# A change to a kernel

A Trainium2 kernel in raw Bass. Each change is traced through the code before it is run; then its result is given, and at the end why.

## The inputs

From the reference program:

~~~python
kernel_name = 'mk_conv_preact_d2_conv_nchw256_r4_c53013'
~~~

The reference program's inputs, by name, type and shape:

~~~text
x: float32 [4, 64, 24, 24]
L0_conv_w_off: float32 [18, 64, 3, 3]
L0_conv_b_off: float32 [18]
L0_conv_w_def: float32 [64, 64, 3, 3]
L0_conv_b_def: float32 [64]
L1_conv_w_off: float32 [27, 64, 3, 3]
L1_conv_b_off: float32 [27]
L1_conv_w: float32 [64, 64, 3, 3]
L1_conv_b: float32 [64]
L1_conv_gamma: float32 [64]
L1_conv_beta: float32 [64]
~~~

## The kernel

This version passes the check below. Parts that the changes do not touch are left out, as marked.

~~~python
from contextlib import ExitStack
import numpy as np
import concourse.bass as bass
from concourse import mybir
F32, F16, I32 = mybir.dt.float32, mybir.dt.float16, mybir.dt.int32
ALU = mybir.AluOpType
ACT = mybir.ActivationFunctionType
AX = mybir.AxisListType
B, C, H, W = 4, 64, 24, 24
HW = H * W
TAPS = 9
LAYERS = 2
PAIRS = B // 2
STAGES = LAYERS * PAIRS
HALF = HW // 2
PADW = W + 2
BANK = 512
GN_EPS = 1e-5
ROWS = 5
REACH = 2
SPAN = ROWS * W
BLOCKS = -(-H // ROWS)
# ... lines 23 to 32 stand in the diff
WINDOWS = THIRD + 2
# ... lines 34 to 39 stand in the diff
def taps_of(w):
    rows = [ky for ky in range(3) if 0 <= w - ky < THIRD]
    return 3 * rows[0], 3 * rows[-1] + 3
CHUNK_WINDOWS = [(0, 8, 1, 9), (2, 3), (4, 5), (6, 7)]
# ... lines 44 to 54 stand in the diff
        put(g, "y", (m, j))
        if m >= PAIRS:
            put(g, "mask", (m, j))
# ... lines 58 to 64 stand in the diff
            put(g, "stats", m)
# ... lines 66 to 84 stand in the diff
    put(g + 2, "final out", 0)
    return at
PLAN = plan()
PE_JOBS = ("norm", "xt", "flag", "y", "mask", "final mean", "final var")
def t_jobs():
    jobs, ends = {}, []
    def add(name, arg):
        if name in PE_JOBS or (name == "conv" and arg[1] == 0):
            jobs[name, arg] = len(jobs)
    for part in head():
        add(*part)
    for g, parts in PLAN.items():
        for part in parts:
            add(*part)
        if g % 27 == 26:
            ends.append(len(jobs))
    for part in (("final mean", 1), ("final var", 1)):
# ... lines 102 to 127 stand in the diff
    same = at[:, None] // 2 == at[None, :] // 2
    ident = np.eye(128, dtype=np.float32)
    pair = np.where(same, 0.5, 0).astype(np.float32)
# ... lines 131 to 141 stand in the diff
    with ctx:
        def sb(name, shape, dt=F32):
            return ctx.enter_context(nc.sbuf_tensor(name, shape, dt))
        def sem(name):
            return ctx.enter_context(nc.semaphore(name))
        x_l = sb("x_l", [128, PAIRS, HW])
        x_mid = sb("x_mid", [128, PAIRS, HW])
        xn = sb("xn", [128, HW])
        xpad = sb("xpad", [128, PADW * PADW])
        xpad_v = xpad[:, :].rearrange("p (h w) -> p h w", h=PADW)
# ... lines 152 to 171 stand in the diff
        gsq = sb("gsq", [128, STAGES])
        gvar = sb("gvar", [128, STAGES])
        rstd = sb("rstd", [128, STAGES])
        minus_half = sb("minus_half", [128, 1])
        warm = sb("warm", [128, 1])
# ... lines 177 to 187 stand in the diff
        yu = sb("yu", [YROWS, 2 * UPX])
        ym = sb("ym", [YROWS, 2 * UPX])
        yh = sb("yh", [YROWS, 2 * UPX], F16)
        ytent = [sb(f"ytent{i}", [YROWS, 2, UPX], F16) for i in range(2)]
        xa = sb("xa", [SPAN, XA_BUFS, 2 * UPX])
        s = [sb(f"s{i}", [SPAN, WINDOWS + THIRD, SLOT]) for i in range(2)]
        val = [sb(f"val{i}", [128, WINDOWS, SLOT]) for i in range(2)]
        zeros = sb("zeros", [1, HALF], F16)
# ... lines 196 to 202 stand in the diff
        ib = ctx.enter_context(nc.psum_tensor("ib", [128, 2, BANK], F32))
        xb = ctx.enter_context(nc.psum_tensor("xb", [128, 2, BANK], F32))
        vb = ctx.enter_context(nc.psum_tensor("vb", [128, 2, BANK], F32))
        ob = ctx.enter_context(nc.psum_tensor("ob", [128, 2, BANK], F32))
        sums, tb = ob[:, 0, :], ob[:, 1, :]
        x_here = [sem(f"x_here{p}") for p in range(PAIRS)]
        wo_here = [sem(f"wo_here{l}") for l in range(LAYERS)]
        wd_here = [sem(f"wd_here{l}") for l in range(LAYERS)]
        vec_here, soon_here, late_here, full_here = sem("vec_here"), sem("soon_here"), sem("late_here"), sem("full_here")
        pos_const = sem("pos_const")
        cleared, warmed = sem("cleared"), sem("warmed")
        t_full, t_free = sem("t_full"), sem("t_free")
        dve_c = sem("dve_c")
        stats_ready, gvar_ready, rstd_ready = sem("stats_ready"), sem("gvar_ready"), sem("rstd_ready")
# ... lines 217 to 224 stand in the diff
        vb_full, val_ready = sem("vb_full"), sem("val_ready")
        sums_full, sums_taken = sem("sums_full"), sem("sums_taken")
        fin_stats, fin_var, fin_rstd, fin_ready = sem("fin_stats"), sem("fin_var"), sem("fin_rstd"), sem("fin_ready")
        relu_ready, res_ready, stored = sem("relu_ready"), sem("res_ready"), sem("stored")
        g_act, g_dve, g_pe, g_sum, g_out = ([sem(f"{n}{m}") for m in range(STAGES)]
                                            for n in ("g_act", "g_dve", "g_pe", "g_sum", "g_out"))
        block = ctx.enter_context(nc.Block())
        def where(m):
            return m // PAIRS, m % PAIRS
        def wait_full(eng, name, arg):
            eng.wait_ge(t_full, JOB[name, arg] + 1)
# ... lines 236 to 249 stand in the diff
        def far(eng, m):
            eng.wait_ge(flag_ready, m + 1)
            return eng.value_load(flag[0:1, m:m + 1], min_val=0, max_val=1) != 0
        @block.sync
        def _(sp):
            def pair_of(a, p):
                return a[2 * p:2 * p + 2].rearrange("i c f -> (i c) f")
# ... lines 257 to 278 stand in the diff
                    n = SPAN - W * r
                    a, b = blk[m % 2], shifted[m % 2]
# ... lines 281 to 299 stand in the diff
            sp.wait_ge(stored, 16 * PAIRS)
# ... lines 301 to 309 stand in the diff
                nc.gpsimd.tensor_tensor(rstd[:, m:m + 1], gvar[:, m:m + 1], minus_half[:, :], ALU.pow)\
                    .then_inc(rstd_ready, 1)
# ... lines 312 to 324 stand in the diff
                    part[name](a)
            for g, parts in PLAN.items():
                clamp(g)
                for name, a in parts:
                    if name in part:
                        part[name](a)
            final_var(1)
        @block.scalar
        def _(act):
            act.dma_start(full[:, :], c_full).then_inc(full_here, 16)
            act.dma_start(vec[:, :], vecs).then_inc(vec_here, 16)
            act.wait_ge(cleared, 1)
            nc.scalar.activation(warm[:, :], minus_half[:, :], ACT.Sigmoid).then_inc(warmed, 1)
            act.wait_ge(vec_here, 16)
            def transposed(a):
                m, i = a
                wait_full(act, "xt", a)
                if i:
                    nc.scalar.activation(blk[m % 2][0:HW - 4 * SPAN, 4, :], tb[0:HW - 4 * SPAN, 0:128], ACT.Copy)\
                        .then_inc(t_free, 1)
                else:
                    nc.scalar.activation(blk[m % 2][:, 0:4, :], tb[0:SPAN, :].rearrange("q (j c) -> q j c", j=4),
                                         ACT.Copy).then_inc(t_free, 1)
# ... lines 348 to 370 stand in the diff
            def rows(a):
                m, j = a
                n = 3 * m + j
                wait_full(act, "y", a)
                if n:
                    act.wait_ge(yu_ready, n)
                nc.scalar.activation(ya[:, :], tb[0:YROWS, 0:2 * UPX], ACT.Abs).then_inc(t_free, 1)
            def y_high(a):
# ... lines 379 to 381 left out
                    act.wait_ge(ytent_ready, n)
                if m < PAIRS:
                    act.wait_ge(yu_ready, n + 1)
                else:
# ... lines 386 to 392 stand in the diff
                        act.wait_ge(s_ready, n - XA_BUFS + 1)
                    nc.scalar.activation(xa[:, n % XA_BUFS, :], xb[0:SPAN, n % 2, 0:2 * UPX], ACT.Abs)\
                        .then_inc(xa_ready, 1)
            def values(g):
# ... lines 397 to 405 left out
                d = val[u % 2]
                if c:
                    nc.scalar.activation(d[:, 2 * c:2 * c + 2, :], v, ACT.Copy).then_inc(val_ready, 1)
                else:
                    nc.scalar.activation(d[:, 0:2, 0:6 * W], v[:, :, 0:6 * W], ACT.Copy).then_inc(val_ready, 1)
                    nc.scalar.activation(d[:, THIRD:THIRD + 2, 3 * W:SLOT], v[:, :, 3 * W:SLOT], ACT.Copy)\
                        .then_inc(val_ready, 1)
            def sums_out(u):
                m, j = divmod(u, 3)
                l, p = where(m)
                if l:
                    act.wait_ge(sums_full, u + 1)
                    nc.scalar.activation(y[:, p, UPX * j:UPX * (j + 1)], sums[:, 0:UPX], ACT.Identity, bias=b_def[l])\
                        .then_inc(sums_taken, 1)
            def general(m):
                l, p = where(m)
                na, nd, np_ = g_steps(l)
# ... lines 423 to 431 stand in the diff
                        act.wait_ge(g_pe[m], np_ * k + np1 * i + 2)
                        nc.scalar.activation(halves(g_xt[:, :]), xb[0:SPAN, :, 0:HALF], ACT.Abs).then_inc(g_act[m], 1)
                        for j in range(BLOCKS):
                            act.wait_ge(g_pe[m], np_ * k + np1 * i + 3 + l + 2 * j)
                            if i or j:
                                act.wait_ge(g_dve[m], nd * k + (nd // 2) * i + 1 + l + 2 * j)
                            nc.scalar.activation(halves(g_yt[:, :]), ib[0:SPAN, :, 0:HALF], ACT.Abs,
                                                 bias=vec[0:SPAN, 7 + j:8 + j]).then_inc(g_act[m], 1)
                        act.wait_ge(g_pe[m], np_ * k + np1 * i + 2 + l + 2 * BLOCKS)
                        r = slice(64 * i, 64 * i + 64)
                        nc.scalar.activation(halves(g_v[r, :]), vb[r, :, 0:HALF], ACT.Copy).then_inc(g_act[m], 1)
                if l:
                    act.wait_ge(g_pe[m], np_ * TAPS + 1)
                    nc.scalar.activation(halves(y[:, p, :]), ob[:, :, 0:HALF], ACT.Identity, bias=b_def[l])\
                        .then_inc(g_out[m], 1)
                act.wait_ge(g_out[m], 1)
            def final_out(p):
# ... lines 449 to 455 stand in the diff
            for g, parts in PLAN.items():
                column_distances(g)
                values(g)
                if g >= 0 and g % TAPS == TAPS - 1:
                    sums_out(g // TAPS)
                for name, a in parts:
                    if name in part:
                        part[name](a)
# ... lines 464 to 466 left out
            final_out(1)
        @block.vector
        def _(dve):
            count = [0]
            def then(ins):
                count[0] += 1
                ins.then_inc(dve_c, 1)
                dve.wait_ge(dve_c, count[0])
            def stats(m):
                dve.wait_ge(x_here[m], 16)
                for i in range(3):
                    nc.vector.bn_stats(bn[:, m, i, :], x_l[:, m, UPX * i:UPX * (i + 1)]).then_inc(dve_c, 1)
                    count[0] += 1
            def aggr(m):
                dve.wait_ge(dve_c, count[0])
                nc.vector.bn_aggr(chan[:, m, :], bn[:, m, :, :]).then_inc(stats_ready, 1)
            def norm(m):
                wait_full(dve, "norm", m)
                nc.vector.tensor_copy(group[:, m, :], tb[:, 0:3]).then_inc(t_free, 1)
                wait_taken(dve, "norm", m)
                then(nc.vector.tensor_tensor(gsq[:, m:m + 1], group[:, m, 2:3], group[:, m, 2:3], ALU.mult))
                nc.vector.tensor_scalar(gvar[:, m:m + 1], group[:, m, 1:2], gsq[:, m:m + 1], GN_EPS, ALU.add, ALU.add)\
                    .then_inc(gvar_ready, 1)
            def source(m):
                return (x_mid if m >= PAIRS else x_l)[:, m % PAIRS, :]
            def normed(m):
                dve.wait_ge(rstd_ready, m + 1)
                if m:
                    dve.wait_ge(xpad_ready, m)
                    wait_full(dve, "xt", (m - 1, 1))
# ... lines 497 to 512 stand in the diff
            def find_far(m):
                wait_full(dve, "flag", m)
                v = tb[0:1, 0:128].rearrange("p (a k d) -> p a k d", a=4, k=16)[:, :, 0:TAPS, 0]
                nc.vector.tensor_reduce(oall[:, m:m + 1], v, axis=AX.XY, op=ALU.max).then_inc(t_free, 1)
                wait_taken(dve, "flag", m)
                nc.vector.tensor_scalar(flag[:, m:m + 1], oall[:, m:m + 1], float(REACH), None, ALU.is_gt)\
                    .then_inc(flag_ready, 1)
            def rows(a):
                m, j = a
                n = 3 * m + j
                wait_taken(dve, "y", a)
                if n:
                    dve.wait_ge(ytent_ready, n)
                    dve.wait_ge(yh_ready, n)
                nc.vector.tensor_scalar(yu[:, :], ya[:, :], 1.0, 1.0, ALU.min, ALU.subtract).then_inc(yu_ready, 1)
            def masked(a):
                m, j = a
                wait_full(dve, "mask", a)
                dve.wait_ge(yu_ready, 3 * m + j + 1)
                nc.vector.tensor_tensor(ym[:, :], tb[0:YROWS, 0:2 * UPX], yu[:, :], ALU.mult).then_inc(t_free, 1)
            def y_low(a):
# ... lines 534 to 536 left out
                if n >= 2:
                    dve.wait_ge(ib_full, TAPS * (n - 1))
                d = ytent[n % 2][:, :, :].rearrange("p i c -> p (i c)")
                nc.vector.tensor_tensor(d, (yu if m < PAIRS else ym)[:, :], yh[:, :], ALU.subtract).then_inc(ytent_ready, 1)
            def sampling(g):
                if at := sampled(g):
                    n, u, k = at
# ... lines 544 to 546 left out
                    dve.wait_ge(ib_full, n + 1)
                    nc.vector.scalar_tensor_tensor(
                        out=s[u % 2][:, k // 3:k // 3 + 2 * THIRD, W * k:W * (k + 1)],
                        in0=xa[:, n % XA_BUFS, :].rearrange("q (r c) -> q r c", c=W), scalar=1.0,
                        in1=ib[0:SPAN, n % 2, 0:2 * UPX].rearrange("q (r c) -> q r c", c=W),
                        op0=ALU.subtract, op1=ALU.mult).then_inc(s_ready, 1)
# ... lines 553 to 560 left out
            def summed_stats(u):
# ... lines 562 to 566 left out
                nc.vector.bn_stats(bn[:, PAIRS + m, j, :], v).then_inc(dve_c, 1)
                count[0] += 1
            def general(m):
# ... lines 570 to 572 left out
                with dve.Fori(0, TAPS) as k:
                    for i in range(2):
# ... lines 575 to 577 left out
                        nc.vector.tensor_scalar(g_xt[:, :], g_xt[:, :], 1.0, 1.0, ALU.min, ALU.subtract).then_inc(g_dve[m], 1)
# ... lines 579 to 583 left out
                        for j in range(BLOCKS):
                            dve.wait_ge(g_act[m], na * k + na1 * i + 2 + j)
                            dve.wait_ge(g_dve[m], done + 1 + l + 2 * j)
                            nc.vector.tensor_scalar(g_yt[:, :], g_yt[:, :], 1.0, 1.0, ALU.min, ALU.subtract).then_inc(g_dve[m], 1)
# ... lines 588 to 591 left out
                if not l:
                    dve.wait_ge(g_pe[m], np_ * TAPS + 1)
                    nc.vector.scalar_tensor_tensor(out=halves(x_mid[:, p, :]), in0=ob[:, :, 0:HALF], scalar=b_def[0],
# ... lines 595 to 597 left out
                for j in range(3):
                    nc.vector.bn_stats(bn[:, PAIRS + m, j, :], v[:, UPX * j:UPX * (j + 1)]).then_inc(g_out[m], 1)
                dve.wait_ge(g_out[m], 4)
            def final_mean(p):
                dve.wait_ge(dve_c, count[0])
                nc.vector.bn_aggr(fin[:, p, 0:2], bn[:, 2 * PAIRS + p, :, :]).then_inc(fin_stats, 1)
                wait_full(dve, "final mean", p)
                nc.vector.tensor_copy(fin[:, p, 2:4], tb[:, 0:2]).then_inc(t_free, 1)
                wait_taken(dve, "final mean", p)
                then(nc.vector.tensor_tensor(fin[:, p, 4:5], fin[:, p, 0:1], fin[:, p, 2:3], ALU.subtract))
                nc.vector.tensor_tensor(fin[:, p, 5:6], fin[:, p, 4:5], fin[:, p, 4:5], ALU.mult).then_inc(fin_stats, 1)
            def final_var(p):
                wait_full(dve, "final var", p)
                nc.vector.tensor_scalar(fin[:, p, 4:5], tb[:, 0:1], fin[:, p, 3:4], GN_EPS, ALU.add, ALU.add)\
                    .then_inc(t_free, 1)
                wait_taken(dve, "final var", p)
                dve.sem_inc(fin_var, 1)
                dve.wait_ge(fin_rstd, p + 1)
                then(nc.vector.tensor_scalar(fin[:, p, 6:7], fin[:, p, 5:6], gamma, None, ALU.mult))
                then(nc.vector.tensor_tensor(fin[:, p, 4:5], fin[:, p, 2:3], fin[:, p, 6:7], ALU.mult))
                nc.vector.tensor_scalar(fin[:, p, 7:8], fin[:, p, 4:5], -1.0, beta, ALU.mult, ALU.add).then_inc(fin_ready, 1)
# ... lines 619 to 625 stand in the diff
            for name, a in head():
                if name in part:
                    part[name](a)
            for g, parts in PLAN.items():
# ... lines 630 to 633 left out
                for name, a in parts:
                    if name in part:
                        part[name](a)
# ... lines 637 to 640 left out
            final_var(1)
            final_out(1)
        @block.tensor
        def _(pe):
            mm = nc.tensor.matmul
            def take(name, arg):
                if JOB[name, arg]:
                    pe.wait_ge(t_free, JOB[name, arg])
            def norm(m):
                pe.wait_ge(stats_ready, m + 1)
                take("norm", m)
                mm(tb[:, 0:2], pair_m, chan[:, m, :], start=True, stop=True)
                mm(tb[:, 2:3], diff_m, chan[:, m, 0:1], start=True, stop=True).then_inc(t_full, 1)
            def transposes(a):
                m, i = a
                pe.wait_ge(xn_ready, m + 1)
                take("xt", a)
                for j in range(4, BLOCKS) if i else range(4):
                    n = min(ROWS, H - ROWS * j)
                    last = nc.tensor.transpose(tb[0:W * n, 128 * (j % 4):128 * (j % 4) + 128],
# ... lines 661 to 678 stand in the diff
                take("flag", m)
                nc.tensor.transpose(tb[0:1, 0:128], omax[:, m:m + 1], ident).then_inc(t_full, 1)
            def rows(a):
# ... lines 682 to 712 stand in the diff
                    return
                m, j = divmod(u, 3)
                c = CHUNK_AT[k]
                n = CHUNKS * u + c
                if c == 0:
                    wait_taken(pe, "xt", (m, 1))
# ... lines 719 to 723 left out
                for w in CHUNK_WINDOWS[c]:
                    at, r = divmod(first(THIRD * j - 1 + w), ROWS)
                    a, b = taps_of(w)
                    x_t = shifted[m % 2][:, at, r - 1, :] if r else blk[m % 2][:, at, :]
                    for i in range(2):
                        last = mm(vb[64 * i:64 * i + 64, n % 2, SLOT * (w % 2) + W * a:SLOT * (w % 2) + W * b],
                                  x_t[:, 64 * i:64 * i + 64], s[u % 2][:, THIRD * i + w, W * a:W * b],
                                  start=True, stop=True)
                last.then_inc(vb_full, 1)
            def weighted(g):
# ... lines 734 to 736 left out
                l, p = where(u // 3)
                for t in W_AT[k]:
                    if t == 0:
                        pe.wait_ge(wd_here[l], 32)
# ... lines 741 to 748 stand in the diff
                for h in range(2):
                    mm(ob[:, h, 0:HALF], zeros[0:1, 0:128], zeros[0:1, 0:HALF], start=True, stop=False,
                       skip_group_check=True)
# ... lines 752 to 761 stand in the diff
                with pe.Fori(0, TAPS) as k:
                    pe.wait_ge(g_sum[m], 4 * k + 4)
                    for i in range(2):
# ... lines 765 to 786 stand in the diff
                                last = mm(vb[64 * i:64 * i + 64, h, 0:HALF], blk[m % 2][0:q, j, 64 * i:64 * i + 64],
                                          g_s[0:q, HALF * h:HALF * (h + 1)], start=j == 0, stop=j == BLOCKS - 1,
                                          skip_group_check=True)
                            last.then_inc(g_pe[m], 1)
                        pe.wait_ge(g_act[m], na * k + na1 * (i + 1))
                    for h in range(2):
                        last = mm(ob[:, h, 0:HALF], g_w[:, :], g_v[:, HALF * h:HALF * (h + 1)], start=False, stop=False,
                                  skip_group_check=True)
                    last.then_inc(g_pe[m], 1)
                pe.wait_ge(g_out[m], 1)
            def final_mean(p):
                pe.wait_ge(fin_stats, 2 * p + 1)
                take("final mean", p)
                mm(tb[:, 0:2], block_m, fin[:, p, 0:2], start=True, stop=True).then_inc(t_full, 1)
            def final_var(p):
                pe.wait_ge(fin_stats, 2 * p + 2)
                take("final var", p)
                mm(tb[:, 0:1], block_m, fin[:, p, 5:6], start=True, stop=True).then_inc(t_full, 1)
            part = {"norm": norm, "xt": transposes, "conv": conv, "flag": largest_offset, "y": rows, "mask": mask_rows,
                    "final mean": final_mean, "final var": final_var}
            pe.wait_ge(full_here, 16)
            for name, a in head():
                if name in part:
                    part[name](a)
            for g, parts in PLAN.items():
# ... lines 812 to 814 left out
                for name, a in parts:
                    if name in part:
                        part[name](a)
# ... lines 818 to 821 left out
            final_var(1)
def kernel(x, L0_conv_w_off, L0_conv_b_off, L0_conv_w_def, L0_conv_b_def,
# ... lines 824 to 826 left out
    def off_rows(a):
        a = np.asarray(a)
        return np.tile(np.pad(a, (0, 32 - a.shape[0])), 4)
# ... lines 830 to 840 left out
    soon, late, full, cols, pos = constants()
# ... lines 842 to 856 left out
~~~

## The check

Each version is built for the chip and then run in the instruction-level simulator with its race detector on. The run must end, and the outputs must be finite and agree with the reference within bounds. A version can fail by a data race, a semaphore race, a deadlock, NaN or inf, wrong values, a read of memory that it has not written, or a refusal by the build. The simulator fills memory that was never written with NaN and refuses most reads of bytes that still belong to an earlier tile. The race detector takes semaphore waits and drains, with what follows from them, as order. Queue order serves between TensorE's matmuls and transposes, except in the row-tile case below; on another engine it does not order a compute instruction's write after an earlier compute instruction's read, whatever the distance. It also counts as data races, when nothing orders them, two engines on one PSUM bank and 32-partition quadrant, reads included; two matmuls from different row tiles of one tiling mode into one bank and quadrant; and two Pool instructions in which different Q7 cores both read or both write the same 16 partitions, the cores being counted from each operand's start partition. A wait on an engine's compute instruction covers its earlier compute instructions. Most reads of SBUF or PSUM bytes last written under another tensor's name are refused, padding included.

## Change 1, to the kernel above

~~~diff
--- before.py
+++ after.py
@@ -23,10 +23,12 @@
 BIG = 32.0
 OFF = 27
 NOFF = 2 * TAPS
-LO, PX, BY, PY, ONE, MHI = 18, 36, 37, 40, 41, 42
-MLO = MHI + TAPS
-KL = (MHI, MLO + TAPS)
-YROWS = 2 * TAPS * ROWS
+OFF_LANES = 68
+PX, BY, ONE, LO, PY = 27, 28, 31, 32, 59
+MLO = 64
+MASK_LANES = MLO + OFF
+YLO = 64
+YROWS = 2 * YLO
 THIRD = 8
 UNITS = STAGES * 3
 UPX = THIRD * W
@@ -34,6 +36,7 @@
 SLOT = TAPS * W
 CHUNKS = 4
 AHEAD = 2
+X_AHEAD = 3
 XA_BUFS = 4
 def first(t):
     return min(max(t - REACH, 0), H - ROWS)
@@ -44,11 +47,10 @@
 CHUNK_AT = {0: 0, 1: 1, 2: 2, 3: 3}
 W_AT = {5: (0, 1), 6: (2, 3), 7: (4, 5), 8: (6, 7, 8)}
 def head():
-    return [("stats", 0), ("aggr", 0), ("norm", 0), ("normed", 0), ("conv", (0, 0)), ("conv", (0, 1)),
-            ("conv", (0, 2)), ("offsets", 0), ("split", 0), ("xt", (0, 0)), ("xt", (0, 1)),
-            ("largest", 0), ("flag", 0), ("y", (0, 0)), ("y high", (0, 0)), ("y low", (0, 0))]
+    return [("stats", 0), ("aggr", 0), ("norm", 0), ("normed", 0), ("conv", (0, 0, 9)), ("offsets", 0), ("split", 0),
+            ("y", (0, 0)), ("y high", (0, 0)), ("y low", (0, 0)), ("xt", (0, 0)), ("xt", (0, 1)), ("largest", 0), ("flag", 0)]
 def plan():
-    at = {g: [] for g in range(-TAPS - AHEAD, UNITS * TAPS)}
+    at = {g: [] for g in range(-TAPS - X_AHEAD, UNITS * TAPS)}
     def put(g, name, arg):
         at[g].append((name, arg))
     def rows(m, j, g):
@@ -58,7 +60,7 @@
         put(g + 1, "y high", (m, j))
         put(g + 1, "y low", (m, j))
     for j in (1, 2):
-        rows(0, j, -14 + 9 * j)
+        rows(0, j, -15 + 9 * j)
     for m in range(1, STAGES):
         g = 27 * (m - 1)
         if m < PAIRS:
@@ -66,19 +68,19 @@
         put(g, "aggr", m)
         put(g + 1, "norm", m)
         put(g + 2, "normed", m)
-        put(g + 3, "xt", (m, 0))
-        put(g + 4, "xt", (m, 1))
         for i in range(3):
-            put(g + 5 + i, "conv", (m, i))
-        put(g + 7, "offsets", m)
-        put(g + 8, "split", m)
+            put(g + 3 + i, "conv", (m, 3 * i, 3 * i + 3))
+        put(g + 5, "offsets", m)
+        put(g + 6, "split", m)
         if m >= PAIRS:
-            put(g + 8, "sigmoid", m)
-            put(g + 9, "mask low", m)
-        put(g + 9, "largest", m)
-        put(g + 10, "flag", m)
+            put(g + 6, "sigmoid", m)
+            put(g + 7, "mask split", m)
+        put(g + 8, "largest", m)
+        put(g + 9, "flag", m)
+        put(g + 14, "xt", (m, 0))
+        put(g + 15, "xt", (m, 1))
         for j in range(3):
-            rows(m, j, g + 13 + 9 * j)
+            rows(m, j, g + 12 + 9 * j)
     g = 27 * (STAGES - 1)
     put(g, "final mean", 0)
     put(g + 1, "final var", 0)
@@ -102,26 +104,29 @@
         add(*part)
     return jobs, ends
 JOB, JOBS_BY = t_jobs()
+def conv_of(m):
+    return m, 0, 3 if m else TAPS
 def constants():
     q_row, q_col = np.arange(SPAN) // W, np.arange(SPAN) % W
-    ex = np.zeros((128, TAPS, SPAN), np.float16)
-    ef = np.zeros((128, TAPS, SPAN), np.float16)
-    em = np.zeros((128, TAPS, SPAN), np.float16)
-    sel = np.zeros((128, TAPS, SPAN), np.float16)
-    ey = np.zeros((128, 2, TAPS, ROWS), np.float16)
-    my = np.zeros((128, 2, TAPS, ROWS), np.float16)
+    ex = np.zeros((128, TAPS, 128), np.float16)
+    ef = np.zeros((128, TAPS, 128), np.float16)
+    em = np.zeros((128, TAPS, 128), np.float16)
+    sel = np.zeros((128, TAPS, 128), np.float16)
+    ey = np.zeros((128, 2, YLO), np.float16)
+    my = np.zeros((128, 2, YLO), np.float16)
     for k in range(TAPS):
-        ex[[2 * k + 1, LO + 2 * k + 1, PX], k] = 1
-        ex[ONE, k] = k % 3 - 1 - q_col
-        ef[[2 * k, LO + 2 * k, PY], k] = 1
-        ef[ONE, k] = k // 3 - 1 - q_row
-        em[[MHI + k, MLO + k], k] = 1
-        ey[[2 * k, LO + 2 * k, BY + k // 3], :, k] = 1
-        ey[ONE, :, k] = -np.arange(ROWS)
-        my[[MHI + k, MLO + k], :, k] = 1
+        rows = slice(ROWS * k, ROWS * (k + 1))
+        ex[[2 * k + 1, LO + 2 * k + 1, PX], k, 0:SPAN] = 1
+        ex[ONE, k, 0:SPAN] = k % 3 - 1 - q_col
+        ef[[2 * k, LO + 2 * k, PY], k, 0:SPAN] = 1
+        ef[ONE, k, 0:SPAN] = k // 3 - 1 - q_row
+        em[[NOFF + k, MLO + NOFF + k], k, 0:SPAN] = 1
+        ey[[2 * k, LO + 2 * k, BY + k // 3], :, rows] = 1
+        ey[ONE, :, rows] = -np.arange(ROWS)
+        my[[NOFF + k, MLO + NOFF + k], :, rows] = 1
         for part in range(2):
             for i in range(ROWS):
-                sel[(part * TAPS + k) * ROWS + i, k, q_row == i] = 1
+                sel[part * YLO + k * ROWS + i, k, 0:SPAN] = q_row == i
     soon = np.concatenate([a.reshape(128, -1) for a in (ey, my, ex, sel)], 1)
     late = np.concatenate([a.reshape(128, -1) for a in (ef, em)], 1)
     at = np.arange(128)
@@ -131,11 +136,11 @@
     diff = np.where(same, -0.5, 0).astype(np.float32) + ident
     block = np.where(at[:, None] // C == at[None, :] // C, 1 / C, 0).astype(np.float32)
     full = np.concatenate([ident, pair, diff, block], 1)
-    low = (at >= TAPS * ROWS).astype(np.float32)
+    low = (at >= YLO).astype(np.float32)
     cols = np.concatenate([low[:, None], np.tile(-ROWS * np.arange(BLOCKS, dtype=np.float32), (128, 1))], 1)
     p = np.arange(HW)
     r = p // W
-    pos = np.stack([p % W] + [r + ky - 1 - np.clip(r + ky - 1 - REACH, 0, H - ROWS) for ky in range(3)] + [r, np.ones(HW)])
+    pos = np.stack([p % W] + [r + ky - 1 - np.clip(r + ky - 1 - REACH, 0, H - ROWS) for ky in range(3)] + [np.ones(HW), r])
     return soon, late, full, cols, np.repeat(pos.astype(np.float16)[:, None], 2, 1)
 def build(nc, x, w_off, w_def, vecs, c_soon, c_late, c_full, c_pos, out):
     ctx = ExitStack()
@@ -152,20 +157,20 @@
         w_o = [sb(f"w_o{l}", [128, TAPS, 64]) for l in range(LAYERS)]
         w_d = [sb(f"w_d{l}", [128, TAPS, 128]) for l in range(LAYERS)]
         vec = sb("vec", [128, 12])
-        soon = sb("soon", [128, 2 * YROWS + 2 * TAPS * SPAN], F16)
-        late = sb("late", [128, 2 * TAPS * SPAN], F16)
+        soon = sb("soon", [128, 2 * YROWS + 2 * TAPS * 128], F16)
+        late = sb("late", [128, 2 * TAPS * 128], F16)
         full = sb("full", [128, 4 * 128])
         b_off = [vec[:, l:l + 1] for l in range(LAYERS)]
         b_def = [vec[:, 2 + l:3 + l] for l in range(LAYERS)]
         gamma, beta = vec[:, 4:5], vec[:, 5:6]
         low_y = vec[0:YROWS, 6:7]
         ident, pair_m, diff_m, block_m = (full[:, 128 * i:128 * (i + 1)] for i in range(4))
-        def tables(v, n):
-            return v.rearrange("p (k q) -> p k q", k=TAPS)[:, :, 0:n]
+        def tables(v):
+            return v.rearrange("p (k q) -> p k q", k=TAPS)
         ey, my = soon[:, 0:YROWS], soon[:, YROWS:2 * YROWS]
-        ex = tables(soon[:, 2 * YROWS:2 * YROWS + TAPS * SPAN], SPAN)
-        sel = tables(soon[:, 2 * YROWS + TAPS * SPAN:], SPAN)
-        ef, em = tables(late[:, 0:TAPS * SPAN], SPAN), tables(late[:, TAPS * SPAN:], SPAN)
+        ex = tables(soon[:, 2 * YROWS:2 * YROWS + TAPS * 128])
+        sel = tables(soon[:, 2 * YROWS + TAPS * 128:])
+        ef, em = tables(late[:, 0:TAPS * 128]), tables(late[:, TAPS * 128:])
         bn = sb("bn", [128, STAGES + PAIRS, 3, 6])
         chan = sb("chan", [128, STAGES, 2])
         group = sb("group", [128, STAGES, 3])
@@ -177,11 +182,12 @@
         off = sb("off", [128, HALF])
         off_c = sb("off_c", [128, HALF])
         sig = sb("sig", [128, HALF])
-        off_h, off_l, sig_h, sig_l = (sb(n, [128, HALF], F16) for n in ("off_h", "off_l", "sig_h", "sig_l"))
+        off_h, sig_h = (sb(n, [128, HALF], F16) for n in ("off_h", "sig_h"))
         omax = sb("omax", [128, STAGES])
         oall = sb("oall", [1, STAGES])
         flag = sb("flag", [1, STAGES], I32)
-        pos = [sb(f"pos{i}", [KL[1], 2, HW], F16) for i in range(2)]
+        pos = [sb(f"pos{i}", [OFF_LANES, 2, HW], F16) for i in range(2)]
+        msk = [sb(f"msk{i}", [MASK_LANES, 2, HW], F16) for i in range(2)]
         blk = [sb(f"blk{i}", [SPAN, BLOCKS, 128]) for i in range(2)]
         shifted = [sb(f"shifted{i}", [SPAN, BLOCKS - 1, ROWS - 1, 128]) for i in range(2)]
         ya = sb("ya", [YROWS, 2 * UPX])
@@ -196,7 +202,7 @@
         y = sb("y", [128, PAIRS, HW])
         fin = sb("fin", [128, PAIRS, 8])
         res = sb("res", [128, PAIRS, HW])
-        g_ex, g_ef, g_em = (sb(n, [KL[1], SPAN], F16) for n in ("g_ex", "g_ef", "g_em"))
+        g_ex, g_ef, g_em = (sb(n, [128, 128], F16) for n in ("g_ex", "g_ef", "g_em"))
         g_w = sb("g_w", [128, 128])
         g_xt, g_yt, g_s = (sb(n, [SPAN, HW]) for n in ("g_xt", "g_yt", "g_s"))
         g_v = sb("g_v", [128, HW])
@@ -217,8 +223,8 @@
         xn_ready, xpad_ready = sem("xn_ready"), sem("xpad_ready")
         shifted_here = [sem(f"shifted_here{i}") for i in range(2)]
         off_ready, omax_ready, flag_ready = sem("off_ready"), sem("omax_ready"), sem("flag_ready")
-        sig_ready, mask_ready = sem("sig_ready"), sem("mask_ready")
-        pos_here = [sem(f"pos_here{i}") for i in range(2)]
+        pos_high, pos_low = sem("pos_high"), sem("pos_low")
+        sig_ready, mask_high, mask_low = sem("sig_ready"), sem("mask_high"), sem("mask_low")
         yu_ready, yh_ready, ytent_ready = sem("yu_ready"), sem("yh_ready"), sem("ytent_ready")
         xb_full, ib_full = sem("xb_full"), sem("ib_full")
         xa_ready, xu_ready, s_ready = sem("xa_ready"), sem("xu_ready"), sem("s_ready")
@@ -236,14 +242,19 @@
         def wait_taken(eng, name, arg):
             eng.wait_ge(t_free, JOB[name, arg] + 1)
         def pos_wait(eng, m):
-            dmas = 8 if m < PAIRS else 8 + 16
-            eng.wait_ge(pos_here[m % 2], 16 * dmas)
+            eng.wait_ge(pos_high, 4 * (m + 1))
+            eng.wait_ge(pos_low, 4 * (m + 1))
+        def quarters(tile, m):
+            for h in range(2):
+                for i in range(2):
+                    r = 64 * h + 32 * i
+                    yield tile[r:r + OFF, :], i, slice(HALF * h, HALF * (h + 1))
         def shifted_wait(eng, m):
             eng.wait_ge(shifted_here[m % 2], 16 * 8 * (m // 2 + 1))
         def halves(v):
             return v.rearrange("p (h c) -> p h c", h=2)
-        def sampled(g):
-            n = g + TAPS + AHEAD
+        def sampled(g, ahead=AHEAD):
+            n = g + TAPS + ahead
             return (n, n // TAPS, n % TAPS) if 0 <= n < UNITS * TAPS else None
         def g_steps(l):
             return 2 * (1 + BLOCKS + 1), 2 * (1 + l + 2 * BLOCKS), 2 * (1 + l + 2 * BLOCKS) + 1
@@ -257,22 +268,18 @@
             sp.dma_start(x_l[:, 0, :], pair_of(x, 0)).then_inc(x_here[0], 16)
             sp.dma_start(w_o[0][:, :, :], w_off[0]).then_inc(wo_here[0], 16)
             sp.dma_start(soon[:, :], c_soon).then_inc(soon_here, 16)
+            sp.wait_ge(cleared, 3)
             for i in range(2):
-                sp.dma_start(pos[i][PX:MHI, :, :], c_pos).then_inc(pos_const, 16)
+                sp.dma_start(pos[i][PX:ONE + 1, :, :], c_pos[0:5]).then_inc(pos_const, 16)
+                sp.dma_start(pos[i][PY:PY + 1, :, :], c_pos[5:6]).then_inc(pos_const, 16)
             sp.dma_start(x_l[:, 1, :], pair_of(x, 1)).then_inc(x_here[1], 16)
-            sp.wait_ge(cleared, 4)
+            sp.wait_ge(cleared, 6)
             for l in range(LAYERS):
                 for i in range(2):
                     sp.dma_start(w_d[l][64 * i:64 * i + 64, :, 64 * i:64 * i + 64], w_def[l]).then_inc(wd_here[l], 16)
                 if l == 0:
                     sp.dma_start(w_o[1][:, :, :], w_off[1]).then_inc(wo_here[1], 16)
             sp.dma_start(late[:, :], c_late).then_inc(late_here, 16)
-            def lanes(m, tile, at, n, lane):
-                for h in range(2):
-                    for i in range(2):
-                        r = 64 * h + 32 * i + at
-                        sp.dma_start(pos[m % 2][lane:lane + n, i, HALF * h:HALF * (h + 1)], tile[r:r + n, :])\
-                            .then_inc(pos_here[m % 2], 16)
             def shifts(m):
                 wait_taken(sp, "xt", (m, 1))
                 for r in range(1, ROWS):
@@ -281,19 +288,7 @@
                     sp.dma_start(b[0:n, :, r - 1, :], a[W * r:SPAN, 0:BLOCKS - 1, :]).then_inc(shifted_here[m % 2], 16)
                     sp.dma_start(b[n:SPAN, :, r - 1, :], a[0:W * r, 1:BLOCKS, :]).then_inc(shifted_here[m % 2], 16)
             for m in range(STAGES):
-                if m:
-                    shifts(m)
-                sp.wait_ge(off_ready, 2 * m + 1)
-                lanes(m, off_h, 0, NOFF, 0)
-                sp.wait_ge(off_ready, 2 * m + 2)
-                lanes(m, off_l, 0, NOFF, LO)
-                if m >= PAIRS:
-                    sp.wait_ge(sig_ready, 2 * (m - PAIRS) + 2)
-                    lanes(m, sig_h, NOFF, TAPS, MHI)
-                    sp.wait_ge(mask_ready, m - PAIRS + 1)
-                    lanes(m, sig_l, NOFF, TAPS, MLO)
-                if not m:
-                    shifts(m)
+                shifts(m)
             for p in range(PAIRS):
                 sp.wait_ge(res_ready, p + 1)
                 sp.dma_start(pair_of(out, p), res[:, p, :]).then_inc(stored, 16)
@@ -301,9 +296,13 @@
         @block.gpsimd
         def _(pool):
             nc.gpsimd.memset(minus_half[:, :], -0.5).then_inc(cleared, 1)
+            for i in range(2):
+                nc.gpsimd.memset(pos[i][:, :, :].bitcast(F32), 0.0).then_inc(cleared, 1)
             nc.gpsimd.memset(xpad[:, :], 0.0).then_inc(cleared, 1)
             for l in range(LAYERS):
                 nc.gpsimd.memset(w_d[l][:, :, :], 0.0).then_inc(cleared, 1)
+            for i in range(2):
+                nc.gpsimd.memset(msk[i][:, :, :].bitcast(F32), 0.0).then_inc(cleared, 1)
             nc.gpsimd.memset(zeros[:, :], 0.0).then_inc(cleared, 1)
             def norm(m):
                 pool.wait_ge(gvar_ready, m + 1)
@@ -312,13 +311,19 @@
             def final_var(p):
                 pool.wait_ge(fin_var, p + 1)
                 nc.gpsimd.tensor_tensor(fin[:, p, 5:6], fin[:, p, 4:5], minus_half[:, :], ALU.pow).then_inc(fin_rstd, 1)
+            def mask_split(m):
+                n = m - PAIRS
+                pool.wait_ge(cleared, 8)
+                pool.wait_ge(sig_ready, 2 * n + 2)
+                for v, i, c in quarters(sig_h, m):
+                    nc.gpsimd.tensor_copy(msk[m % 2][0:OFF, i, c], v).then_inc(mask_high, 1)
             def clamp(g):
-                if at := sampled(g):
+                if at := sampled(g, X_AHEAD):
                     n = at[0]
                     pool.wait_ge(xa_ready, n + 1)
                     v = xa[:, n % XA_BUFS, :]
                     nc.gpsimd.tensor_scalar(v, v, 1.0, 0.0, ALU.min, ALU.max).then_inc(xu_ready, 1)
-            part = {"norm": norm, "final var": final_var}
+            part = {"norm": norm, "mask split": mask_split, "final var": final_var}
             pool.wait_ge(cleared, 1)
             for name, a in head():
                 if name in part:
@@ -348,23 +353,31 @@
             def normed(m):
                 act.wait_ge(xn_ready, m + 1)
                 if m:
-                    wait_full(act, "conv", (m - 1, 0))
+                    wait_full(act, "conv", conv_of(m - 1))
                 else:
-                    act.wait_ge(cleared, 2)
+                    act.wait_ge(cleared, 4)
                 nc.scalar.activation(xpad_v[:, 1:H + 1, 1:W + 1], xn[:, :].rearrange("p (h w) -> p h w", h=H), ACT.Copy)\
                     .then_inc(xpad_ready, 1)
             def offsets(m):
                 l, p = where(m)
-                wait_full(act, "conv", (m, 0))
+                wait_full(act, "conv", conv_of(m))
                 if m:
-                    act.wait_ge(off_ready, 2 * m)
+                    act.wait_ge(pos_low, 4 * m)
                     act.wait_ge(omax_ready, m)
+                if m > PAIRS:
+                    act.wait_ge(mask_low, 4 * (m - PAIRS))
                 nc.scalar.activation(off[:, :], tb[:, 0:HALF], ACT.Identity, bias=b_off[l]).then_inc(t_free, 1)
+            def split(m):
+                act.wait_ge(cleared, 3)
+                act.wait_ge(off_ready, 2 * m + 1)
+                for v, i, c in quarters(off_h, m):
+                    nc.scalar.activation(pos[m % 2][0:OFF, i, c], v, ACT.Copy).then_inc(pos_high, 1)
             def sigmoid(m):
                 n = m - PAIRS
-                wait_taken(act, "conv", (m, 0))
+                wait_taken(act, "conv", conv_of(m))
                 if n:
-                    act.wait_ge(mask_ready, n)
+                    act.wait_ge(mask_low, 4 * n)
+                    act.wait_ge(mask_high, 4 * n)
                 nc.scalar.activation(sig[:, :], off[:, :], ACT.Sigmoid).then_inc(sig_ready, 1)
                 act.wait_ge(sig_ready, 2 * n + 1)
                 nc.scalar.activation(sig_h[:, :], sig[:, :], ACT.Copy).then_inc(sig_ready, 1)
@@ -386,7 +399,7 @@
                     wait_taken(act, "mask", a)
                 nc.scalar.activation(yh[:, :], (yu if m < PAIRS else ym)[:, :], ACT.Identity, scale=low_y).then_inc(yh_ready, 1)
             def column_distances(g):
-                if at := sampled(g):
+                if at := sampled(g, X_AHEAD):
                     n = at[0]
                     act.wait_ge(xb_full, n + 1)
                     if n >= XA_BUFS:
@@ -423,9 +436,9 @@
                 act.wait_ge(late_here, 16)
                 with act.Fori(0, TAPS) as k:
                     act.wait_ge(g_pe[m], np_ * k + 1)
-                    nc.scalar.activation(g_ex[0:KL[l], :], ex[0:KL[l], bass.ds(k, 1), :], ACT.Copy).then_inc(g_sum[m], 1)
-                    nc.scalar.activation(g_ef[0:KL[l], :], ef[0:KL[l], bass.ds(k, 1), :], ACT.Copy).then_inc(g_sum[m], 1)
-                    nc.scalar.activation(g_em[0:KL[l], :], em[0:KL[l], bass.ds(k, 1), :], ACT.Copy).then_inc(g_sum[m], 1)
+                    nc.scalar.activation(g_ex[:, :], ex[:, bass.ds(k, 1), :], ACT.Copy).then_inc(g_sum[m], 1)
+                    nc.scalar.activation(g_ef[:, :], ef[:, bass.ds(k, 1), :], ACT.Copy).then_inc(g_sum[m], 1)
+                    nc.scalar.activation(g_em[:, :], em[:, bass.ds(k, 1), :], ACT.Copy).then_inc(g_sum[m], 1)
                     nc.scalar.activation(g_w[:, :], w_d[l][:, bass.ds(k, 1), :], ACT.Copy).then_inc(g_sum[m], 1)
                     for i in range(2):
                         na1, np1 = na // 2, (np_ - 1) // 2
@@ -449,7 +462,7 @@
                 act.wait_ge(fin_ready, p + 1)
                 nc.scalar.activation(res[:, p, :], y[:, p, :], ACT.Relu, scale=fin[:, p, 6:7], bias=fin[:, p, 7:8])\
                     .then_inc(relu_ready, 1)
-            part = {"normed": normed, "xt": transposed, "offsets": offsets, "sigmoid": sigmoid, "y": rows, "y high": y_high, "final out": final_out}
+            part = {"normed": normed, "xt": transposed, "offsets": offsets, "split": split, "sigmoid": sigmoid, "y": rows, "y high": y_high, "final out": final_out}
             for name, a in head():
                 if name in part:
                     part[name](a)
@@ -497,16 +510,20 @@
                 nc.vector.tensor_scalar(xn[:, :], source(m), group[:, m, 0:1], rstd[:, m:m + 1], ALU.subtract, ALU.mult)\
                     .then_inc(xn_ready, 1)
             def split(m):
-                wait_taken(dve, "conv", (m, 0))
+                wait_taken(dve, "conv", conv_of(m))
                 if m:
-                    pos_wait(dve, m - 1)
+                    dve.wait_ge(pos_high, 4 * m)
                 nc.vector.tensor_scalar(off_h[:, :], off[:, :], -BIG, BIG, ALU.max, ALU.min).then_inc(off_ready, 1)
-                then(nc.vector.tensor_scalar(off_c[:, :], off[:, :], -BIG, BIG, ALU.max, ALU.min))
-                dve.wait_ge(off_ready, 2 * m + 1)
-                nc.vector.tensor_tensor(off_l[:, :], off_c[:, :], off_h[:, :], ALU.subtract).then_inc(off_ready, 1)
-            def mask_low(m):
-                dve.wait_ge(sig_ready, 2 * (m - PAIRS) + 2)
-                nc.vector.tensor_tensor(sig_l[:, :], sig[:, :], sig_h[:, :], ALU.subtract).then_inc(mask_ready, 1)
+                nc.vector.tensor_scalar(off_c[:, :], off[:, :], -BIG, BIG, ALU.max, ALU.min).then_inc(off_ready, 1)
+                dve.wait_ge(off_ready, 2 * m + 2)
+                for (v, i, c), (high, _, _) in zip(quarters(off_c, m), quarters(off_h, m)):
+                    nc.vector.tensor_tensor(pos[m % 2][LO:LO + OFF, i, c], v, high, ALU.subtract).then_inc(pos_low, 1)
+            def mask_split(m):
+                n = m - PAIRS
+                dve.wait_ge(cleared, 8)
+                dve.wait_ge(sig_ready, 2 * n + 2)
+                for (v, i, c), (high, _, _) in zip(quarters(sig, m), quarters(sig_h, m)):
+                    nc.vector.tensor_tensor(msk[m % 2][MLO:MLO + OFF, i, c], v, high, ALU.subtract).then_inc(mask_low, 1)
             def largest(m):
                 nc.vector.tensor_reduce(omax[:, m:m + 1], off[:, :], axis=AX.X, op=ALU.max, apply_absolute_value=True)\
                     .then_inc(omax_ready, 1)
@@ -619,7 +636,7 @@
             def final_out(p):
                 dve.wait_ge(relu_ready, p + 1)
                 nc.vector.tensor_tensor(res[:, p, :], res[:, p, :], x_mid[:, p, :], ALU.add).then_inc(res_ready, 1)
-            part = {"stats": stats, "aggr": aggr, "norm": norm, "normed": normed, "split": split, "mask low": mask_low,
+            part = {"stats": stats, "aggr": aggr, "norm": norm, "normed": normed, "split": split, "mask split": mask_split,
                     "largest": largest, "flag": find_far, "y": rows, "mask": masked, "y low": y_low,
                     "final mean": final_mean, "final var": final_var, "final out": final_out}
             dve.wait_ge(vec_here, 16)
@@ -661,18 +678,18 @@
                                                xn[:, SPAN * j:SPAN * j + W * n], ident)
                 last.then_inc(t_full, 1)
             def conv(a):
-                m, i = a
+                m, t0, t1 = a
                 l, p = where(m)
-                if i == 0:
+                if t0 == 0:
                     pe.wait_ge(wo_here[l], 16)
                     pe.wait_ge(xpad_ready, m + 1)
-                    take("conv", (m, 0))
-                for t in range(3 * i, 3 * i + 3):
+                    take("conv", a)
+                for t in range(t0, t1):
                     for h in range(2):
                         last = mm(tb[64 * h:64 * h + 64, 0:HALF], w_o[l][:, t, :],
-                                  xpad_v[:, 12 * h + i:12 * h + i + 12, t % 3:t % 3 + W],
+                                  xpad_v[:, 12 * h + t // 3:12 * h + t // 3 + 12, t % 3:t % 3 + W],
                                   start=t == 0, stop=t == TAPS - 1)
-                if i == 2:
+                if t1 == TAPS:
                     last.then_inc(t_full, 1)
             def largest_offset(m):
                 pe.wait_ge(omax_ready, m + 1)
@@ -682,31 +699,42 @@
                 m, j = a
                 l, p = where(m)
                 pe.wait_ge(soon_here, 16)
-                pe.wait_ge(pos_const, 32)
+                pe.wait_ge(pos_const, 64)
                 pos_wait(pe, m)
                 take("y", a)
-                mm(tb[0:YROWS, 0:2 * UPX], ey[0:KL[l], :], pos[m % 2][0:KL[l], :, UPX * j:UPX * (j + 1)],
-                   start=True, stop=True).then_inc(t_full, 1)
+                for d in range(2):
+                    last = mm(tb[64 * d:64 * d + 64, 0:2 * UPX], ey[0:OFF_LANES, 64 * d:64 * d + 64],
+                              pos[m % 2][:, :, UPX * j:UPX * (j + 1)], start=True, stop=True)
+                last.then_inc(t_full, 1)
             def mask_rows(a):
                 m, j = a
+                pe.wait_ge(mask_high, 4 * (m - PAIRS + 1))
+                pe.wait_ge(mask_low, 4 * (m - PAIRS + 1))
                 take("mask", a)
-                mm(tb[0:YROWS, 0:2 * UPX], my[0:KL[1], :], pos[m % 2][:, :, UPX * j:UPX * (j + 1)],
-                   start=True, stop=True).then_inc(t_full, 1)
+                for d in range(2):
+                    last = mm(tb[64 * d:64 * d + 64, 0:2 * UPX], my[0:MASK_LANES, 64 * d:64 * d + 64],
+                              msk[m % 2][:, :, UPX * j:UPX * (j + 1)], start=True, stop=True)
+                last.then_inc(t_full, 1)
             def spread(g):
-                if at := sampled(g):
+                if at := sampled(g, X_AHEAD):
                     n, u, k = at
                     m, j = divmod(u, 3)
-                    l, p = where(m)
                     pos_wait(pe, m)
                     if n >= 2:
                         pe.wait_ge(xa_ready, n - 1)
-                    mm(xb[0:SPAN, n % 2, 0:2 * UPX], ex[0:KL[l], k, :], pos[m % 2][0:KL[l], :, UPX * j:UPX * (j + 1)],
-                       start=True, stop=True).then_inc(xb_full, 1)
+                    for d in range(2):
+                        last = mm(xb[64 * d:64 * d + 64, n % 2, 0:2 * UPX], ex[0:OFF_LANES, k, 64 * d:64 * d + 64],
+                                  pos[m % 2][:, :, UPX * j:UPX * (j + 1)], start=True, stop=True)
+                    last.then_inc(xb_full, 1)
+                if at := sampled(g):
+                    n, u, k = at
                     pe.wait_ge(ytent_ready, u + 1)
                     if n >= 2:
                         pe.wait_ge(s_ready, n - 1)
-                    mm(ib[0:SPAN, n % 2, 0:2 * UPX], sel[0:YROWS, k, :], ytent[u % 2][:, :, :],
-                       start=True, stop=True).then_inc(ib_full, 1)
+                    for d in range(2):
+                        last = mm(ib[64 * d:64 * d + 64, n % 2, 0:2 * UPX], sel[:, k, 64 * d:64 * d + 64],
+                                  ytent[u % 2][:, :, :], start=True, stop=True)
+                    last.then_inc(ib_full, 1)
             def products(g):
                 u, k = divmod(g, TAPS)
                 if g < 0 or k not in CHUNK_AT:
@@ -741,8 +769,10 @@
                         pe.wait_ge(val_ready, 5 * (u + 1))
                         if u:
                             pe.wait_ge(sums_taken, u)
-                    last = mm(sums[:, 0:UPX], w_d[l][:, t, :], val[u % 2][:, t // 3:t // 3 + THIRD, W * t:W * (t + 1)],
-                              start=t == 0, stop=t == TAPS - 1)
+                    for i in range(2):
+                        last = mm(sums[64 * i:64 * i + 64, 0:UPX], w_d[l][:, t, 64 * i:64 * i + 64],
+                                  val[u % 2][:, t // 3:t // 3 + THIRD, W * t:W * (t + 1)],
+                                  start=t == 0, stop=t == TAPS - 1)
                 if t == TAPS - 1:
                     last.then_inc(sums_full, 1)
             def clear_sums():
@@ -752,10 +782,11 @@
             def general(m):
                 l, p = where(m)
                 na, nd, np_ = g_steps(l)
-                pe.wait_ge(cleared, 5)
+                pe.wait_ge(cleared, 9)
                 pe.wait_ge(sums_taken, 3 * m + 3)
                 pe.wait_ge(t_free, JOBS_BY[m])
                 pe.wait_ge(s_ready, min(UNITS * TAPS, 27 * (m + 1) + TAPS + AHEAD))
+                pe.wait_ge(xa_ready, min(UNITS * TAPS, 27 * (m + 1) + TAPS + X_AHEAD))
                 clear_sums()
                 pe.sem_inc(g_pe[m], 1)
                 ps = pos[m % 2]
@@ -765,22 +796,22 @@
                         na1, nd1, np1 = na // 2, nd // 2, (np_ - 1) // 2
                         done = nd * k + nd1 * i
                         for h in range(2):
-                            last = mm(xb[0:SPAN, h, 0:HALF], g_ex[0:KL[l], :], ps[0:KL[l], i, HALF * h:HALF * (h + 1)],
+                            last = mm(xb[0:SPAN, h, 0:HALF], g_ex[0:OFF_LANES, 0:SPAN], ps[:, i, HALF * h:HALF * (h + 1)],
                                       start=True, stop=True)
                         last.then_inc(g_pe[m], 1)
                         if l:
                             pe.wait_ge(g_act[m], na * k + na1 * i + 1)
                             for h in range(2):
-                                last = mm(xb[0:SPAN, h, 0:HALF], g_em[0:KL[l], :],
-                                          ps[0:KL[l], i, HALF * h:HALF * (h + 1)], start=True, stop=True)
+                                last = mm(xb[0:SPAN, h, 0:HALF], g_em[0:MASK_LANES, 0:SPAN],
+                                          msk[m % 2][:, i, HALF * h:HALF * (h + 1)], start=True, stop=True)
                             last.then_inc(g_pe[m], 1)
                         for j in range(BLOCKS):
                             q = min(SPAN, HW - SPAN * j)
                             if j:
                                 pe.wait_ge(g_act[m], na * k + na1 * i + 1 + j)
                             for h in range(2):
-                                last = mm(ib[0:SPAN, h, 0:HALF], g_ef[0:KL[l], :],
-                                          ps[0:KL[l], i, HALF * h:HALF * (h + 1)], start=True, stop=True)
+                                last = mm(ib[0:SPAN, h, 0:HALF], g_ef[0:OFF_LANES, 0:SPAN],
+                                          ps[:, i, HALF * h:HALF * (h + 1)], start=True, stop=True)
                             last.then_inc(g_pe[m], 1)
                             pe.wait_ge(g_dve[m], done + 3 + l + 2 * j)
                             for h in range(2):
~~~

### Trace

1. Hunks in order.
- Constants: new lanes `PX, BY, ONE, LO, PY = 27, 28, 31, 32, 59`, `OFF_LANES` 68, `MASK_LANES` 91, `YROWS` 128.
- `X_AHEAD = 3`; `head`, `plan` reordered; `conv` takes (m, t0, t1); `conv_of`.
- Tables widened to 128 columns; `pos` rows reordered; `low` at `YLO`.
- `soon`, `late`, `g_ex/g_ef/g_em` resized; `off_l`, `sig_l` removed; `msk` added.
- Semaphores `pos_high`, `pos_low`, `mask_high`, `mask_low`; `quarters`.
- SP: constant DMAs split, `lanes` removed.
- Pool: four new memsets, `mask_split`, clamp at `X_AHEAD`.
- ScalarE: `split` writes `pos[0:27]`; new waits.
- VectorE: `split` writes `pos[32:59]`, `mask_split` writes `msk[64:91]`.
- TensorE: matmuls split into 64-column halves on `tb`, `xb`, `ib`, `sums`; new waits in `general`.

2. Do the `cleared` counts match? Pool order: `minus_half` 1, `pos` 2-3, `xpad` 4, `w_d` 5-6, `msk` 7-8, `zeros` 9. SP waits 3 and 6, `normed` 4, ScalarE `split` 3, both `mask_split` 8, `general` 9. Each names the right memset. VectorE `split(0)` has no `cleared` wait, but `wait_taken(dve, "conv", ...)` follows `offsets(0)`, which follows `normed(0)` with `cleared >= 4`. Ordered through that chain.

3. Who writes which lanes of `pos`? ScalarE writes `0:OFF` = 0..26, the first DMA 27..31, VectorE `LO:LO + OFF` = 32..58, the second DMA 59; 60..67 keep the memset zeros. The ranges are disjoint. The new `pos` rows are column, three row terms, ones, r; they land on 27, 28..30, 31, 59, which are PX, BY, ONE, PY. Four DMAs give 64, equal to `pe.wait_ge(pos_const, 64)`. Lanes 18..26 and 50..58 carry mask channels in layer 1 and meet zero rows of `ex`, `ef`, `ey`; they are finite if the host padding of `w_off` is, which is left out. `msk`: high mask on 18+k, low on 64+18+k, the rows set in `my` and `em`; 82..90 fits 91 lanes. The lane maps agree.

4. Are the operands legal? `quarters` yields starts 0, 32, 64, 96 with 27 partitions, each inside one quadrant. In VectorE `split` both inputs start at r, so they share a quadrant, as the Trainium skill, "VectorE: DVE Perf Modes", requires of two SBUF inputs; the output start may differ. `bitcast(F32)` halves an even 576-element row. Matmul outputs start at 0 or 64 with 384 columns, within one bank; contractions of 68 and 91 start at partition 0, so no second row tile appears. `start=True` on half i of `sums` clears bits only on its own two quadrants. Shape match: `ey[0:68, ...]` against `pos` of 68 lanes.

5. Does Pool `mask_split` trip the Q7 rule? It issues four `nc.gpsimd.tensor_copy(msk[m % 2][0:OFF, i, c], v)` with no wait between them. Reads: `sig_h` partitions 0..26, 32..58, 64..90, 96..122, no 16-partition group shared between two copies. Writes: every copy starts at partition 0 of `msk`, so counted from that operand's start, core 0 writes 0..15 and core 1 writes 16..26 in all four. The same cores write the same groups. Against the memset of `msk`, also started at 0, `pool.wait_ge(cleared, 8)` orders it anyway. Neighbouring `clamp` instructions touch `xa` only. No pair has different cores on one group.

6. Are `off`, `off_h`, `off_c` reused safely? `offsets(m)` writes `off` after `pos_low >= 4m` (VectorE's reads in `split(m-1)` precede those increments), `omax_ready >= m`, and for m = 3 `mask_low >= 4`, which follows `sig_ready >= 2` and so covers ScalarE's own Sigmoid read. `off_h` is rewritten after `pos_high >= 4m` (ScalarE readers). Its VectorE readers, the four `tensor_tensor` of `split(m-1)`, are covered because `wait_taken` follows `offsets(m)`, which waited on `pos_low >= 4m`. `off_ready` counts 2 per stage: ScalarE waits 2m+1, VectorE 2m+2, all increments from one engine. `sig` and `sig_h` for n = 1 wait `mask_low 4`, `mask_high 4`. All closed by printed waits.

7. Is `pos[m % 2]` overwritten while TensorE reads stage m-2? `split(2)` sits at g = 33 and follows conv(2) completion through `t_full` and `t_free`; conv(2) ends at g = 32 on TensorE. Stage 0's last reads: `xb` for n = 26 at g = 14, `rows(0, 2)` at g = 3, `general(0)` near g = 26. A wait on the conv matmul covers these earlier ones. ScalarE `split(2)` waits `off_ready >= 5`, which follows the same chain. Each `msk` buffer serves one stage only. No overlap remains.

8. Does the moved `xt` still hold? `normed(m)` on VectorE waits `wait_full(dve, "xt", (m - 1, 1))`: for m = 2 at g = 29, xt(1) is at 14 and 15. Stage 1 products begin at g = 27, after. `blk[0]` is rewritten at g = 41 after TensorE job xt(2), later than stage 0 products at g ≤ 21, `general(0)`, and the wait on `shifts(0)`, whose line in `products` is left out. `shifts(2)` follows `t_free` of xt(2,1), so `shifted[0]` readers are done. In `head`, each engine walks jobs in one list order: norm, conv, y, xt, xt, flag; no engine waits on a later job. `conv_of(0)` = (0, 0, 9) and `conv_of(1)` = (1, 0, 3) are the keys `add` registers.

9. Does the three-ahead pipeline deadlock or collide? The plan starts at g = -12, n = 0 for `xb`; `ib` starts at g = -11. At step g, `xb` n = g+12 waits `xa_ready >= n-1`, the read of bank n % 2 at n-2. ScalarE waits `s_ready >= n-3` = g+9, i.e. sampling of g+8, issued at step g-3. Slot n % 4 is free by then. Stage 1 first `xb` is n = 27 at g = 15, `split(1)` at g = 6. Unit u = 1: `ib` n = 9 at g = -2, `y low (0,1)` at g = -5, waiting `ib_full` of the unit two back. Unit 3: rows at g = 12, `y low` at 13 waits `ib_full >= 18`, reached at g = 6; `ib` n = 27 at g = 16. Last: n = 107 at g = 95. In `general(0)`, steps through g = 26 give `xa_ready` 39 = 27+9+3 and `s_ready` 38; the constants agree, capped at 108. The call site of `general` is left out.

10. Are the new `ytent` rows finite and harmless? Columns 45..63 of each `ey` half are zero, so `tb` gets 0, `yu` = -1, or `ym` = 0 with masks; all 128 rows are written. `sel` is nonzero only on rows 64·part + 5k + i, so those rows add nothing. `low_y` switches at 64 and reads `vec[0:128, 6:7]`, full height. `xb` and `ib` rows 120..127 are written as zero and not read.

11. Values: the split is high = f16(clamp), low = clamp - high, as before, copied exactly. The halves split only the output columns of `w_d` and keep all its contraction rows, so halved `sums` matmuls give the same sums. SBUF grows by about 4.6 KB for `msk` and under 1 KB for the tables, less 1.1 KB; a limit is not near on the printed buffers.

12. Weighing: no fault is found that is certain. The riskiest new access is the set of four unsynchronised Pool copies into `msk[m % 2][0:OFF, i, c]`; it is closed by the output starting at partition 0 in each copy and the inputs lying in distinct quadrants, with `pool.wait_ge(cleared, 8)` before. Next is the rewrite of `off_h`, closed by `act.wait_ge(pos_low, 4 * m)`. Residual risk lies in left-out waits under the moved schedule. The version is expected to pass.

Verdict before the run: it passes the check (chance of passing: 70 in 100).

### Result

The version failed with a data race.

~~~text
RaceCondition: Serialization hazard (Pool instruction with Q7 core 2 reading SBUF partitions 32-47 then Pool instruction with Q7 core 0 reading SBUF partitions 32-47): the earlier instruction is Pool instruction #64 and engine Pool is only synchronized with Pool instructions through #62 when the current instruction issues; two Q7 cores both reading, or both writing, the same 16 SBUF partitions at the same time can corrupt data and hang the Pool engine (seen on trn2 hardware). Make the Pool engine wait for the earlier instruction's completion before it issues the current one.
Earlier instruction:
I-220 :  PL TensorScalarPtr wait:S[xa_ready]>=47 out=[dt.float32@xa_set+768:[[1536, 120], [1, 384]]] in=[dt.float32@xa_set+768:[[1536, 120], [1, 384]], 1, 0] op0=AluOpType.min reverse0=False op1=AluOpType.max reverse1=False apply_transpose=False is_tensor_scalar_addr=False is_scalar_tensor_tensor=False is_tensor_tensor_scan=False negate_second_output=False  update:S[xu_ready]++1
Current instruction:
I-224 :  PL TensorCopy out=[dt.float16@msk0_set+576:[[1152, 27], [1, 288]]] in=[dt.float16@sig_h_set+9216:[[288, 27], [1, 288]]]  update:S[mask_high]++1
~~~

## Trying a fix

The earlier instruction, #64, is `clamp(34)`: n = 34 + 12 = 46, hence its `xa_ready` wait of 47. It reads 120 partitions of `xa` from partition 0, so core 2 reads 32-47. The current one is the second copy of the added Pool `mask_split(2)`. It reads `sig_h` from partition 32, so core 0 reads 32-47. Step 5 compared written groups and dismissed the clamps because they touch another tensor, but the rule goes by partitions. `cleared` and `sig_ready` leave Pool synchronised only through #62. The next clamp has the mirror hazard: its cores 2, 4 and 6 reread groups that core 0 read in the copies. One repair is Pool waits on both sides of the copies. Among the four copies, reads are disjoint and writes keep their cores, so none is needed between them.

~~~diff
--- before.py
+++ after.py
@@ -316,6 +316,8 @@
                 pool.wait_ge(cleared, 8)
                 pool.wait_ge(sig_ready, 2 * n + 2)
+                pool.wait_ge(xu_ready, 27 * (m - 1) + 7 + TAPS + X_AHEAD + 1)
                 for v, i, c in quarters(sig_h, m):
                     nc.gpsimd.tensor_copy(msk[m % 2][0:OFF, i, c], v).then_inc(mask_high, 1)
+                pool.wait_ge(mask_high, 4 * (n + 1))
             def clamp(g):
                 if at := sampled(g, X_AHEAD):
~~~

`mask_split` runs right after the clamp of step 27(m-1)+7, so the `xu_ready` counts are 47 and 74, exactly the clamps issued by then. The `mask_high` counts are 4 and 8, complete before the next clamp. Both semaphores are raised only by earlier Pool instructions, so no deadlock or uncounted increment arises. The remaining risk is a second fault in stages 2 and 3, such as the mask matmuls or `general`, which the stopped run had not reached. Chance of passing: 83 in 100.

The patched version passed the check.

The run confirms that Pool waits on both sides of the copies satisfy the check; neither wait was tested alone, and the patched version was not run on a chip. The patch cures the fault and keeps the whole change, giving up the overlap of the copies with the clamps before and after them. The code shows no other place to mend.

## Why change 1 failed

The rule comes from the check and the message: it goes by 16-partition groups, whatever the tensor. The Trainium skill, "GPSIMD Engine Reference", confirms that consecutive Pool instructions are no barrier between cores. In the passing kernel the printed Pool operands all start at partition 0, so each group always fell to the same core and needed no wait. The message reports corruption and hangs seen on trn2 hardware.

The trace in hindsight. Step 5 asked the right question and closed it wrongly: "Neighbouring `clamp` instructions touch `xa` only. No pair has different cores on one group." It assumed that a different tensor rules out the conflict. The printed code was enough: `xa` is `[SPAN, XA_BUFS, 2 * UPX]` with SPAN 120, `quarters` starts three of its four inputs above partition 0, and the Pool loop runs `clamp(g)` just before the parts, with no wait on `xu_ready`.

The quarters at 64 and 96 pair with the clamp the same way, though the message does not report them; the patched version's waits cover them too. Step 12 repeated the false closure, "the inputs lying in distinct quadrants".

The counts in steps 2, 3, 8 and 9 recount correctly, and the trace named no second fault. The 384 columns of step 4 hold for the new halves on `tb`, `xb` and `ib`; the halves on `sums` write `UPX` = 192 columns, which also lie within one bank. One remark in step 9 is off without harm: for unit 1 the guard `if n >= 2:` in `y_low` skips the wait on `ib_full`, since no unit stands two back.

To carry over. When a change adds or moves a Pool compute instruction, shifts the start of its operands, or drops a wait between two of them, map cores to partitions for it and for every Pool compute instruction before and after it that no wait orders against it, including those on other tensors, reads against reads and writes against writes. For this rule a wait or an explicit drain is needed only where different cores both read or both write one group of 16 partitions, which takes two operands with different start partitions.
